# A change to a kernel

A Trainium2 kernel in raw Bass. Each change is traced through the code before it is run; then its result is given, and at the end why.

## The inputs

From the reference program:

~~~python
kernel_name = 'mk_adaln_d1_jaxref_r8_e04ca5'
~~~

The reference program's inputs, by name, type and shape:

~~~text
L0_attn_x: float32 [8, 256, 256]
L0_attn_qkv_w: float32 [768, 256]
L0_attn_proj_w: float32 [256, 256]
L0_attn_proj_b: float32 [256]
L0_ffn_gate_w: float32 [16, 256]
L0_ffn_w1: bfloat16 [16, 176, 256]
L0_ffn_w2: bfloat16 [16, 256, 176]
L0_ffn_w3: bfloat16 [16, 176, 256]
L0_ffn_sw1: bfloat16 [352, 256]
L0_ffn_sw2: bfloat16 [256, 352]
L0_ffn_sw3: bfloat16 [352, 256]
L0_c: float32 [8, 256]
L0_wmod: float32 [256, 1536]
~~~

## The kernel

This version passes the check below. Parts that the changes do not touch are left out, as marked.

~~~python
from contextlib import ExitStack
import concourse.bass as bass
import numpy as np
from concourse import mybir
F32 = mybir.dt.float32
I32 = mybir.dt.int32
BF16 = mybir.dt.bfloat16
ALU = mybir.AluOpType
ACT = mybir.ActivationFunctionType
AX = mybir.AxisListType
B, N, D = 8, 256, 256
T = B * N
P = 128
C = D // P
TT = T // P
U = N // P
HEADS, HD, WIN = 32, 8, 8
QB = 16
KB = 2 * QB
GH = 8
OC = GH * HD
G = D // OC
BL = P // QB
NBLK = G * GH
PADN = WIN + N + WIN
EPS = 1e-5
E, I, SI, TOPK = 16, 176, 352, 2
IH = I // 2
SK = -(-SI // P)
PARTS = 3
PB = 32 * PARTS
NS = T * TOPK // P + E
RING = 4
GT = 4
GROUPS = TT // GT
STAGE = 2 * C * 6 * D
REST = C * E * SI - STAGE
EARLY = TT - U
NONE = 8192
FC = {}
_w = 0
for _n, _k in (("ident", P), ("window", QB), ("octets", KB), ("nhalf", 2), ("rev", E), ("lane", P), ("tile", NS),
               ("turn", TOPK * TT), ("row1", 1), ("one", E)):
    FC[_n] = (_w, _w + _k)
    _w += _k
FCW = _w
BCW = P + U * BL * QB + 2 * P
def build(nc, x, wqkvT, projT, proj_b, cT, wmod, gateT, w13T, w2T, sw13T, sw2T, cf, cb, out):
    ctx = ExitStack()
    with ctx:
        def sb(name, shape, dt=F32):
            return ctx.enter_context(nc.sbuf_tensor(name, shape, dt))
        def sem(name):
            return ctx.enter_context(nc.semaphore(name))
        class Region:
            def __init__(self, tensor):
                self.tensor, self.at = tensor, 0
            def take(self, pattern, shape, dt=F32):
                n = int(np.prod([v for v in shape])) * (2 if dt == BF16 else 4) // 4
                v = self.tensor[:, self.at:self.at + n]
                self.at += n
                assert self.at <= self.tensor.shape[1]
                if dt != F32:
                    v = v.bitcast(dt)
                if len(shape) == 1:
                    return v
                names = pattern.split()
                return v.rearrange(f"p ({pattern}) -> p {pattern}", **dict(zip(names[1:], shape[1:])))
        first_region = sb("first_region", [P, C * 6 * D])
        setup = Region(first_region)
# ... lines 71 to 111 left out
        S = region[:, at:at + 2048].rearrange("p (u h q) -> p u h q", u=U, h=GH)
        PT = region[:, at + 2048:at + 4096].rearrange("p (u h q) -> p u h q", u=U, h=GH)
# ... lines 114 to 117 left out
        w13 = region[:, 0:C * E * SI].rearrange("p (c e i) -> p c e i", c=C, e=E)
        yk = region[:, 0:TOPK * TT * D].rearrange("p (k t d) -> p k t d", k=TOPK, t=TT)
        w2 = sb("w2", [IH, 2, E, D])
        OT = attn.take("u c t", (U, C, P,))
# ... lines 122 to 127 left out
        sw2 = sb("sw2", [P, SK, D])
        score = sb("score", [P, TT, E])
        cand = sb("cand", [P, TT, E])
        oh = sb("oh", [P, TOPK, TT, E])
        ohb = sb("ohb", [P, TT + 1, E], BF16)
        top = sb("top", [P, TOPK, TT])
        rtop = sb("rtop", [P, TOPK, TT])
        gatew = sb("gatew", [P, TOPK, TT])
        den = sb("den", [P, TT])
        cnt = sb("cnt", [P, 4, E])
        cnti = sb("cnti", [P, E], I32)
        pos = sb("pos", [P, TOPK * TT])
        posi = sb("posi", [P, 3, TOPK * TT], I32)
        posf = sb("posf", [P, 2, TOPK * TT])
        act_g = late.take("j t", (2, GT * P,))
        hid_g = late.take("j f t", (2, SK, GT * P,))
        yg = late.take("j d", (2, D,))
        lane_oh = [xT[:, k, 0:T // 2].bitcast(BF16).rearrange("p (t l) -> p t l", l=P) for k in range(TOPK)]
        tile_oh = late.take("k s", (TOPK * TT, NS,), BF16)
        val = late.take("k v s", (TOPK * TT, 2, NS,), BF16)
        owner = late.take("s e", (NS, E,))
        slot = sb("slot", [P, 4, NS])
# ... lines 150 to 160 left out
        nhalf = cft[:, FC["nhalf"][0]:FC["nhalf"][1]]
        rev, lane, tileno, turn, row1, one = (cft[:, FC[n][0]:FC[n][1]] for n in (
            "rev", "lane", "tile", "turn", "row1", "one"))
        identb = cbt[:, 0:P]
        before = cbt[:, BCW - 2 * P:BCW - P]
        onesb = cbt[:, BCW - P:BCW]
        addmask = cbt[:, P:P + U * BL * QB].rearrange("p (u b t) -> p u b t", u=U, t=QB)
        bank = [ctx.enter_context(nc.psum_tensor(f"bank{i}", [P, 1024], F32)) for i in range(4)]
        SP = [bank[0], bank[1]]
        ZP = [bank[2][:, u * 512:u * 512 + D].rearrange("p (c t) -> p c t", c=C) for u in range(U)]
        SM = [bank[2][:, u * 512 + D:u * 512 + 2 * D].rearrange("p (c t) -> p c t", c=C) for u in range(U)]
        M0 = bank[3][:, 0:512]
        M1 = bank[3][:, 512:1024]
        M = [M0, M1]
        MB = [M[u][:, 0:C * P].rearrange("p (c t) -> p c t", c=C) for u in range(U)]
        LG = M1[:, C * P:C * P + U * E].rearrange("p (u e) -> p u e", u=U)
        def SA(n):
            return bank[n % 2][:, 0:GT * P]
        def SB(n):
            return bank[n % 2][:, 512:512 + GT * P]
        UPS = 3
        def UP(s):
            k = s % UPS
            return bank[k // 2][:, (k % 2) * 512:(k % 2) * 512 + 2 * I]
        RTP = bank[1][:, 512:512 + C * P]
        def HT(s):
            return bank[2][0:IH, (s % 2) * 512:(s % 2) * 512 + 2 * P].rearrange("p (k t) -> p k t", t=P)
        def YP(s):
            return bank[3][:, (s % 2) * 512:(s % 2) * 512 + D]
        ranks = bank[2][:, 0:(TT + 1) * E]
        sitting = bank[2][:, 512:512 + 2 * NS]
        vd = nc.dram_tensor("vd", [2, PADN, D], F32, kind="Internal").ap()
        moddram = nc.dram_tensor("moddram", [B, 6 * D], F32, kind="Internal").ap()
        hslots = nc.dram_tensor("hslots", [NS * P, D], F32, kind="Internal").ap()
        hslots_t = hslots.rearrange("(s p) d -> p s d", p=P)
        yrows = nc.dram_tensor("yrows", [TOPK * T, D], F32, kind="Internal").ap()
        l2_st, l2_mv, l2_ve, l2_rs, l2_xn, l2_mu, l2_h = (sem("l2_" + n) for n in (
            "st", "mv", "ve", "rs", "xn", "mu", "h"))
        xT_p, xT_s, lg_p, lg_s = (sem(n) for n in ("xT_p", "xT_s", "lg_p", "lg_s"))
        ld_g, ld_sw, ld_w2, ld_ew, w_s = (sem(n) for n in ("ld_g", "ld_sw", "ld_w2", "ld_ew", "w_s"))
        su_p, su_s, su_m, sy_p, sy_s, sh_s = (sem("s" + n) for n in ("u_p", "u_s", "u_m", "y_p", "y_s", "h_s"))
        rt, ohb_s, early_p, rank_p, pos_s, row_w = (sem(n) for n in (
            "rt", "ohb_s", "early_p", "rank_p", "pos_s", "row_w"))
        row_z = sem("row_z")
        val_s, slot_p, who_s, exp_s = (sem(n) for n in ("val_s", "slot_p", "who_s", "exp_s"))
# ... lines 206 to 228 left out
        def wait(eng, s, v):
            if not (isinstance(v, int) and v <= 0):
                eng.wait_ge(s, v)
        def over(main):
            for it in range(B):
                main(it, it == 0, min(2, B - 1 - it))
        x_t = x.rearrange("(t p) d -> p t d", p=P)
        @block.sync
        def _(sp):
            sp.dma_start(cts[:, :, :], cT.rearrange("(c p) b -> p c b", p=P)).then_inc(ld_c, 16)
            wmod_t = wmod.rearrange("(c p) n -> p c n", p=P)
            def load_wmod(k):
                sp.dma_start(wms[:, :, k * 512:(k + 1) * 512], wmod_t[:, :, k * 512:(k + 1) * 512]).then_inc(ld_wm[k], 16)
            def load_x(b):
                sp.dma_start(xs[:, U * b:U * b + U, :], x_t[:, U * b:U * b + U, :]).then_inc(ld_x[b], 16)
# ... lines 244 to 252 left out
            def spread_q(b):
                wait(sp, q_s, b + 1)
                wait(sp, s_p, U * b)
                for h in range(GH):
                    sp.dma_start(qbd[h:P:GH, :, h, :], qT[h:P:GH, :, :]).then_inc(q_e, 16)
            def values_out(b):
                wait(sp, v_s, b + 1)
                wait(sp, v_e, 16 * G * (b - 1))
                sp.dma_start(vd[b % 2, WIN:WIN + N].rearrange("(u p) d -> p u d", p=P), vS[:, :, :]).then_inc(v_w, 16)
            def values_in(b):
                wait(sp, v_w, 16 * (b + 1))
                wait(sp, z_p, U * b)
                for o in range(G):
                    rows = vd[b % 2, :, OC * o:OC * (o + 1)]
                    sp.dma_start(vbd[KB * o:KB * (o + 1), :, o, :],
                                 bass.AP(rows.tensor, rows.offset, [[D, KB], [QB * D, N // QB], [1, OC]])).then_inc(v_e, 16)
            def modulation(b):
                wait(sp, l2_h, b - 1)
                wait(sp, mod_ld, 16 * b)
                sp.dma_start(modb[:, b % 2, :], moddram[b, 2 * D:5 * D].partition_broadcast(P)).then_inc(mod_ld, 16)
# ... lines 273 to 292 left out
            def load_rows(s):
                if s == 0:
                    sp.wait_ge(row_w, 16 * TOPK * TT)
                if s == 0:
                    sp.wait_ge(sy_p, TT)
                wait(sp, rT_p, s - RING + 1)
                sp.dma_start(rows[:, s % RING, :], hslots[P * s:P * s + P]).then_inc(fetch[s % RING], 16)
            for s in range(NS):
                load_rows(s)
            y_t = yrows.rearrange("(k b u p) d -> b p k u d", k=TOPK, u=U, p=P)
            sp.wait_ge(y_p, NS)
            for k in range(RING):
                sp.wait_ge(put[k], 16 * (NS // RING))
            for b in range(B):
                for k in range(TOPK):
                    sp.dma_start(yk[:, k, U * b:U * b + U, :], y_t[b, :, k]).then_inc(ld_y[b], 16)
            out_t = out.rearrange("(b u p) d -> b p u d", u=U, p=P)
# ... lines 310 to 314 left out
        def _(gp):
# ... lines 316 to 320 left out
            gp.memset(ones_row[:, :], 1.0)
            gp.memset(ohb[:, :, :], 0.0).then_inc(pads, 1)
            gp.memset(zeros[:, :], 0.0).then_inc(pads, 1)
            gp.memset(expert[:, :], 0).then_inc(pads, 1)
            def load_shared():
                gp.dma_start(sw13[:, :, :], sw13T).then_inc(ld_sw, 16)
                gp.dma_start(sw2[:, :, :], sw2T).then_inc(ld_sw, 16)
            def load_second(k):
                for e in range(0, E, E // 2):
                    gp.dma_start(w2[:, k, e:e + E // 2, :], w2T[:, k, e:e + E // 2, :]).then_inc(ld_w2, 16)
            gp.wait_ge(ld_w, 64)
            def rstd1(b):
                wait(gp, ln_ve, b + 1)
                gp.tensor_tensor(rstd[:, :], ve[:, :], nhalf, ALU.pow).then_inc(ln_rs, 1)
            def rstd2(b):
                wait(gp, l2_ve, b + 1)
                gp.tensor_tensor(rstd2s[:, :], ve2[:, :], nhalf, ALU.pow).then_inc(l2_rs, 1)
            def modulated(b):
                wait(gp, l2_xn, b + 1)
                wait(gp, mod_ld, 16 * (b + 1))
                gp.tensor_tensor(h2[:, :, :], h2[:, :, :],
                                 modb[:, b % 2, 2 * D:3 * D].unsqueeze(1).to_broadcast([P, U, D]), ALU.mult).then_inc(l2_mu, 1)
                wait(gp, l2_mu, b + 1)
                gp.tensor_tensor(hx[:, U * b:U * b + U, :], h2[:, :, :],
                                 modb[:, b % 2, D:2 * D].unsqueeze(1).to_broadcast([P, U, D]), ALU.add).then_inc(l2_h, 1)
            def main(it, first, after):
                if not first:
                    modulated(it - 1)
                if after > 1:
                    rstd1(it + 2)
                if it == 0:
                    load_shared()
                elif it < 3:
                    load_second(it - 1)
                rstd2(it)
# ... lines 356 to 359 left out
            def place_rows(k, t):
                gp.indirect_dma_start(hslots, bass.IndirectOffsetOnAxis(ap=posi[:, 0, k * TT + t:k * TT + t + 1], axis=0),
                                      hx[:, t, :], None).then_inc(row_w, 16)
            gp.wait_ge(row_z, 16 * B)
            for k in range(TOPK):
                gp.wait_ge(pos_s, k + 1)
                for t in range(TT):
                    place_rows(k, t)
            def give(s):
                if s == 0:
                    gp.wait_ge(who_s, 2)
                wait(gp, yo_s, s + 1)
                gp.indirect_dma_start(yrows, bass.IndirectOffsetOnAxis(ap=sloti[:, s:s + 1], axis=0),
                                      yo[:, s % RING, :], None, bounds_check=TOPK * T - 1,
                                      oob_is_err=False).then_inc(put[s % RING], 16)
            for s in range(NS):
                give(s)
            for b in range(B):
                gp.wait_ge(f_b, b + 1)
                v = yk[:, 0, U * b:U * b + U, :]
                gp.tensor_tensor(v, v, gbb[:, b, :].unsqueeze(1).to_broadcast([P, U, D]),
                                 ALU.mult).then_inc(f_c, 1)
        @block.scalar
        def _(act):
# ... lines 384 to 393 left out
            def scaled_h(b):
                wait(act, hT_p, b + 1)
                if b == 0:
                    act.wait_ge(modT_s, 1)
                for c in range(C):
                    last = act.activation(hT[:, c, :], M0[:, c * N:(c + 1) * N], ACT.Identity,
                                          scale=modT[:, 2 + c, b:b + 1], bias=modT[:, c, b:b + 1])
                last.then_inc(hT_s, 1)
            def keep_q(b):
                wait(act, q_p, b + 1)
                wait(act, q_e, 16 * GH * b)
                act.activation(qT[:, :, :].rearrange("p c n -> p (c n)"), M1, ACT.Copy).then_inc(q_s, 1)
            def keep_k(b):
                wait(act, k_p, b + 1)
                if b == 0:
                    act.wait_ge(pads, 2)
                wait(act, s_p, U * b)
                act.activation(kT[:, :, WIN:WIN + N], M0.rearrange("p (c n) -> p c n", c=C), ACT.Copy).then_inc(k_s, 1)
            def keep_v(b):
                wait(act, v_p, b + 1)
                wait(act, v_w, 16 * b)
                act.activation(vS[:, :, :].rearrange("p u d -> p (u d)"), M1, ACT.Copy).then_inc(v_s, 1)
            def turned_h(b):
                wait(act, xT_p, b + 1)
                if b == 0:
                    act.wait_ge(mod_st, 16)
                for u in range(U):
                    t = U * b + u
                    last = act.activation(xT[:, :, t * P:(t + 1) * P], MB[u], ACT.Copy)
                last.then_inc(xT_s, 1)
            def gate_exp(b):
                wait(act, lg_p, b + 1)
                act.activation(score[:, U * b:U * b + U, :], LG, ACT.Exp, scale=-1.0).then_inc(lg_s, 1)
            def exponent(it, u):
                n = U * it + u
                wait(act, pt_p, n + 1)
                wait(act, z_p, n - U + 1)
                act.activation(PT[:, u].rearrange("p h q -> p (h q)"), SP[u][:, :], ACT.Exp).then_inc(pt_s, 1)
            def main(it, first, after):
                if after:
                    scaled_h(it + 1)
                    keep_q(it + 1)
                exponent(it, 0)
                if after:
                    keep_k(it + 1)
                exponent(it, 1)
                if after:
                    keep_v(it + 1)
                if not first:
                    turned_h(it - 1)
                    gate_exp(it - 1)
                if it == 0:
                    act.wait_ge(pads, 7)
                slots = slice(it * (NS // B), (it + 1) * (NS // B))
                act.dma_start(hslots_t[:, slots], zeros[:, :].unsqueeze(1).to_broadcast([P, NS // B, D])).then_inc(row_z, 16)
                if it == 1:
                    act.wait_ge(mod_p, 3)
                    act.dma_start(staged[:, :], w13T[:, 0:STAGE]).then_inc(ld_ew, 16)
            scaled_h(0)
            keep_q(0)
            keep_k(0)
            keep_v(0)
            over(main)
            def silu_g(n):
                p = SI - (SK - 1) * P if n % SK == SK - 1 else P
                wait(act, su_p, n + 1)
                wait(act, su_m, n - 1)
                act.activation(act_g[0:p, n % 2, :], SA(n)[0:p], ACT.Silu).then_inc(su_s, 1)
            w13f = region[:, 0:C * E * SI]
            def widen(at, n, k, of):
                m = n // of
                act.activation(w13f[:, at + k * m:at + (k + 1) * m], staged[:, k * m:(k + 1) * m],
                               ACT.Copy).then_inc(w_s, 1)
            silu_g(0)
            silu_g(1)
            turned_h(B - 1)
            gate_exp(B - 1)
            silu_g(2)
            act.wait_ge(z_p, TT)
            act.wait_ge(ld_ew, 16)
            for n in range(3, SK * GROUPS):
                silu_g(n)
                if n < 7:
                    widen(0, STAGE, n - 3, 4)
                if n == 7:
                    act.wait_ge(w_s, 4)
                    act.dma_start(staged[:, 0:REST], w13T[:, STAGE:]).then_inc(ld_ew, 16)
            act.wait_ge(ld_ew, 32)
            for k in range(4):
                widen(STAGE, REST, k, 4)
            def silu(s):
                wait(act, up_p, s + 1)
                wait(act, hid_s, s - 1)
                act.activation(act_s[:, s % 2, :], UP(s)[:, 0:I], ACT.Silu).then_inc(silu_s, 1)
            def turned_hidden(s):
                wait(act, ht_p, s + 1)
                wait(act, y_p, s - 1)
                act.activation(hT2[0:IH, s % 2], HT(s), ACT.Copy).then_inc(ht_s, 1)
            def result(s):
                wait(act, y_p, s + 1)
                wait(act, put[s % RING], 16 * (s // RING))
                act.activation(yo[:, s % RING, :], YP(s), ACT.Copy).then_inc(yo_s, 1)
            silu(0)
            silu(1)
            for s in range(NS):
                turned_hidden(s)
                if s + 2 < NS:
                    silu(s + 2)
# ... lines 502 to 504 left out
            for b in range(B):
                act.wait_ge(ld_y[b], 16 * TOPK)
                for u in range(U):
                    last = act.activation(yk[:, 0, U * b + u], yk[:, 0, U * b + u], ACT.Copy,
# ... lines 509 to 511 left out
        def _(dve):
            def stats(xt, k):
                for u in range(U):
                    last = dve.bn_stats(bst[:, u], xt(u))
                last.then_inc(ln_st, 1)
                wait(dve, ln_st, k)
                for u in range(U):
                    last = dve.bn_aggr(mv[:, u], bst[:, u])
                last.then_inc(ln_mv, 1)
                wait(dve, ln_mv, k)
                dve.tensor_scalar(ve[:, :], mv[:, :, 1], EPS, None, ALU.add).then_inc(ln_ve, 1)
            def ln1_stats(b):
                dve.wait_ge(ld_x[b], 16)
                stats(lambda u: xs[:, U * b + u, :], b + 1)
            def ln1_apply(b):
                wait(dve, ln_rs, b + 1)
                wait(dve, hT_p, b)
                for u in range(U):
                    last = dve.tensor_scalar(xn[:, u], xs[:, U * b + u, :], mv[:, u, 0:1], rstd[:, u:u + 1],
                                             ALU.subtract, ALU.mult)
                last.then_inc(ln_xn, 1)
            dve.wait_ge(c_exp, 1)
            dve.tensor_scalar(csig[:, :, :], csig[:, :, :], 1.0, None, ALU.add).then_inc(c_den, 1)
            dve.wait_ge(c_den, 1)
            dve.reciprocal(csig[:, :, :], csig[:, :, :]).then_inc(c_inv, 1)
            dve.wait_ge(c_inv, 1)
            dve.tensor_tensor(cts[:, :, :], cts[:, :, :], csig[:, :, :], ALU.mult).then_inc(c_silu, 1)
            dve.wait_ge(mod_p, 1)
            dve.tensor_copy(modrow[:, 0:D], bank[0][0:B, 0:D])
            dve.tensor_scalar(modrow[:, D:2 * D], bank[0][0:B, D:2 * D], 1.0, None, ALU.add).then_inc(mod_c, 1)
            ln1_stats(0)
            ln1_apply(0)
# ... lines 544 to 548 left out
            dve.tensor_copy(modrow[:, 2 * D:4 * D], bank[0][0:B, 512:1024])
            dve.tensor_scalar(modrow[:, 4 * D:5 * D], bank[1][0:B, 0:D], 1.0, None, ALU.add)
            dve.tensor_copy(modrow[:, 5 * D:6 * D], bank[1][0:B, D:2 * D]).then_inc(mod_r, 1)
            dve.wait_ge(mod_r, 1)
            for i, k in enumerate((2, 5)):
                g = modrow[:, k * D:(k + 1) * D]
                dve.tensor_scalar(gtmp[:, i], g, 0.0, 2.0, ALU.is_ge, ALU.mult)
                last = dve.scalar_tensor_tensor(gtmp[:, 2 + i], g, -1.0, g, ALU.mult, ALU.max)
            last.then_inc(g_sgn, 1)
            dve.wait_ge(g_sgn, 1)
            dve.tensor_scalar(gtmp[:, 0:2], gtmp[:, 0:2], -1.0, None, ALU.add)
            dve.tensor_scalar(gtmp[:, 2:4], gtmp[:, 2:4], 0.25, None, ALU.max).then_inc(g_abs, 1)
            dve.wait_ge(g_abs, 1)
            for i, k in enumerate((2, 5)):
                last = dve.tensor_tensor(modrow[:, k * D:(k + 1) * D], gtmp[:, i], gtmp[:, 2 + i], ALU.mult)
            last.then_inc(g_fin, 1)
            def by_window(it, u):
                n = U * it + u
                wait(dve, s_p, n + 1)
                wait(dve, pt_p, n - U + 1)
                dve.tensor_tensor(S[:, u].rearrange("p h (b t) -> p h b t", t=QB),
                                  SP[u][:, :].rearrange("p (b h t) -> p h b t", b=BL, h=GH),
                                  window.unsqueeze(1).unsqueeze(1).to_broadcast([P, GH, BL, QB]), ALU.mult).then_inc(s_m, 1)
            def less_maximum(it, u):
                n = U * it + u
                wait(dve, st_p, n + 1)
                sv = SP[u][:, :].rearrange("p (k j) -> p k j", j=KB)
                dve.tensor_reduce(mx[:, u], sv, AX.X, ALU.max).then_inc(s_mx, 1)
                wait(dve, s_mx, n + 1)
                dve.tensor_tensor(S[:, u].rearrange("p h (o j) -> p (h o) j", j=KB), sv,
                                  mx[:, u, :].unsqueeze(2).to_broadcast([P, NBLK, KB]), ALU.subtract).then_inc(s_sub, 1)
            def over_sum(it, u):
                n = U * it + u
                wait(dve, z_p, n + 1)
                dve.reciprocal(rsum[:, u], SM[u]).then_inc(z_r, 1)
                wait(dve, z_r, n + 1)
                wait(dve, pr_p, n - U + 1)
                dve.tensor_tensor(OT[:, u], ZP[u], rsum[:, u], ALU.mult).then_inc(o_s, 1)
            def residual(it, u):
                n = U * it + u
                wait(dve, pr_p, n + 1)
                wait(dve, mod_ld, 16 * (it + 1))
                dve.tensor_tensor(ao[:, u], SP[u][:, 512:512 + D], modb[:, it % 2, 0:D], ALU.mult).then_inc(ga_s, 1)
                wait(dve, ga_s, n + 1)
                dve.tensor_tensor(xs[:, n, :], xs[:, n, :], ao[:, u], ALU.add).then_inc(x1_s, 1)
            def ln2_stats(it):
                wait(dve, x1_s, U * it + U)
                for u in range(U):
                    last = dve.bn_stats(bst2[:, u], xs[:, U * it + u, :])
                last.then_inc(l2_st, 1)
                wait(dve, l2_st, it + 1)
                for u in range(U):
                    last = dve.bn_aggr(mv2[:, u], bst2[:, u])
                last.then_inc(l2_mv, 1)
                wait(dve, l2_mv, it + 1)
                dve.tensor_scalar(ve2[:, :], mv2[:, :, 1], EPS, None, ALU.add).then_inc(l2_ve, 1)
            def ln2_apply(it):
                wait(dve, l2_rs, it + 1)
                wait(dve, l2_h, it)
                for u in range(U):
                    last = dve.tensor_scalar(h2[:, u], xs[:, U * it + u, :], mv2[:, u, 0:1], rstd2s[:, u:u + 1],
                                             ALU.subtract, ALU.mult)
                last.then_inc(l2_xn, 1)
            def main(it, first, after):
                less_maximum(it, 0)
                by_window(it, 1)
                if not first:
                    ln2_apply(it - 1)
                less_maximum(it, 1)
                if after > 1:
                    ln1_stats(it + 2)
                over_sum(it, 0)
                if after > 1:
                    ln1_apply(it + 2)
                residual(it, 0)
                over_sum(it, 1)
                if after:
                    by_window(it + 1, 0)
                residual(it, 1)
                ln2_stats(it)
            dve.wait_ge(ld_pb, 16 * PARTS)
            dve.tensor_copy(pb3[:, :], pb[:, :]).then_inc(pb_s, 1)
            for k in range(1, PARTS):
                dve.wait_ge(pb_s, 2 * k - 1)
                for q in range(k, PARTS):
                    a = slice(32 * q, 32 * q + 32)
                    last = dve.tensor_tensor(pb[a, :], pb[a, :], pb3[a, :], ALU.subtract)
                last.then_inc(pb_s, 1)
                dve.wait_ge(pb_s, 2 * k)
                for q in range(k, PARTS):
                    a = slice(32 * q, 32 * q + 32)
                    last = dve.tensor_copy(pb3[a, :], pb[a, :])
                last.then_inc(pb_s, 1)
            by_window(0, 0)
            over(main)
            ln2_apply(B - 1)
            links = [0]
            def link(ins):
                links[0] += 1
                ins.then_inc(rt, 1)
                dve.wait_ge(rt, links[0])
            TK = TOPK * TT
            def chances(a, z):
                link(dve.tensor_scalar(score[:, a:z], score[:, a:z], 1.0, None, ALU.add))
                link(dve.reciprocal(score[:, a:z], score[:, a:z]))
            def pick(k, a, z):
                n = [P, z - a, E]
                revb = rev.unsqueeze(1).to_broadcast(n)
                link(dve.tensor_reduce(top[:, k, a:z], score[:, a:z], AX.X, ALU.max))
                link(dve.tensor_tensor(cand[:, a:z], score[:, a:z], top[:, k, a:z].unsqueeze(2).to_broadcast(n),
                                       ALU.is_equal))
                link(dve.tensor_tensor(cand[:, a:z], cand[:, a:z], revb, ALU.mult))
                link(dve.tensor_reduce(rtop[:, k, a:z], cand[:, a:z], AX.X, ALU.max))
                link(dve.tensor_tensor(oh[:, k, a:z], rtop[:, k, a:z].unsqueeze(2).to_broadcast(n), revb, ALU.is_equal))
                if k == 0:
                    link(dve.scalar_tensor_tensor(score[:, a:z], oh[:, 0, a:z], -2.0, score[:, a:z], ALU.mult, ALU.add))
            def chosen(a, z):
                dve.tensor_tensor(ohb[:, a:z, :], oh[:, 0, a:z], oh[:, 1, a:z], ALU.add).then_inc(ohb_s, 1)
            def gates():
                link(dve.tensor_tensor(den[:, :], top[:, 0], top[:, 1], ALU.add))
                link(dve.reciprocal(den[:, :], den[:, :]))
                dve.tensor_tensor(gatew[:, :, :], top[:, :, :], den[:, :].unsqueeze(1).to_broadcast([P, TOPK, TT]),
                                  ALU.mult)
            def first_tiles():
                dve.wait_ge(rank_p, 1)
                link(dve.tensor_scalar(cnti[:, :], ranks[:, TT * E:TT * E + E], float(P - 1), None, ALU.add))
                link(dve.tensor_scalar(cnti[:, :], cnti[:, :], P.bit_length() - 1, None, ALU.arith_shift_right))
                link(dve.tensor_copy(cnt[:, 0], cnti[:, :]))
                link(dve.tensor_tensor_scan(cnt[:, 1], one, cnt[:, 0], 0.0, ALU.mult, ALU.add))
                link(dve.tensor_tensor(cnt[:, 2], cnt[:, 1], cnt[:, 0], ALU.subtract))
                link(dve.tensor_scalar(cnt[:, 3], cnt[:, 2], float(P), None, ALU.mult))
                link(dve.tensor_tensor(cand[:, :, :], ranks[:, 0:TT * E].rearrange("p (t e) -> p t e", e=E),
                                       cnt[:, 3].unsqueeze(1).to_broadcast([P, TT, E]), ALU.add))
            def places(k):
                a = slice(k * TT, (k + 1) * TT)
                link(dve.tensor_tensor(oh[:, k], oh[:, k], cand[:, :, :], ALU.mult))
                link(dve.tensor_reduce(pos[:, a], oh[:, k], AX.X, ALU.add))
                dve.tensor_copy(posi[:, 0, a], pos[:, a]).then_inc(pos_s, 1)
            def owners():
                link(dve.tensor_tensor(owner[:, :, :], tileno.unsqueeze(2).to_broadcast([P, NS, E]),
                                       cnt[:, 1].unsqueeze(1).to_broadcast([P, NS, E]), ALU.is_ge))
                link(dve.tensor_reduce(slot[:, 0], owner[:, :, :], AX.X, ALU.add))
                dve.tensor_scalar(expert[:, 1:NS + 1], slot[:, 0], float(E - 1), None, ALU.min).then_inc(exp_s, 1)
            def lanes():
                dve.wait_ge(pos_s, TOPK)
                link(dve.tensor_scalar(posi[:, 1], posi[:, 0], P - 1, None, ALU.bitwise_and))
                link(dve.tensor_scalar(posi[:, 2], posi[:, 0], P.bit_length() - 1, None, ALU.arith_shift_right))
                link(dve.tensor_copy(posf[:, :, :], posi[:, 1:3]))
            def lane_onehot(k):
                wait(dve, su_p, SK * GROUPS // 2)
                dve.tensor_tensor(lane_oh[k], lane.unsqueeze(1).to_broadcast([P, TT, P]),
                                  posf[:, 0, k * TT:(k + 1) * TT].unsqueeze(2).to_broadcast([P, TT, P]), ALU.is_equal)
            def tile_onehot():
                link(dve.tensor_tensor(tile_oh[:, :, :], tileno.unsqueeze(1).to_broadcast([P, TK, NS]),
                                       posf[:, 1].unsqueeze(2).to_broadcast([P, TK, NS]), ALU.is_equal))
                dve.tensor_tensor(val[:, :, 0], tile_oh[:, :, :], turn.unsqueeze(2).to_broadcast([P, TK, NS]), ALU.mult)
                dve.tensor_scalar(val[:, :, 1], tile_oh[:, :, :], row1, None, ALU.mult).then_inc(val_s, 1)
            def who():
                dve.wait_ge(slot_p, 1)
                dve.tensor_copy(slot[:, 0:2], sitting.rearrange("p (k s) -> p k s", k=2)).then_inc(who_s, 1)
                dve.wait_ge(who_s, 1)
                link(dve.scalar_tensor_tensor(slot[:, 2], slot[:, 0], float(P), slot[:, 1], ALU.mult, ALU.add))
                link(dve.tensor_scalar(slot[:, 3], slot[:, 1], 0.0, float(NONE), ALU.is_equal, ALU.mult))
                dve.scalar_tensor_tensor(sloti[:, :], slot[:, 2], -1.0, slot[:, 3], ALU.add, ALU.add).then_inc(who_s, 1)
            def times_b(n):
                p = SI - (SK - 1) * P if n % SK == SK - 1 else P
                g, f = divmod(n, SK)
                wait(dve, su_s, n + 1)
                wait(dve, sy_p, GT * (g - 1))
                dve.tensor_tensor(hid_g[0:p, g % 2, f, :], act_g[0:p, n % 2, :], SB(n)[0:p], ALU.mult).then_inc(su_m, 1)
            def base(t):
                wait(dve, sy_p, t + 1)
                dve.tensor_tensor(yg[:, t % 2, :], YP(t), gbb[:, t // U, :], ALU.mult).then_inc(sy_s, 1)
                wait(dve, sy_s, t + 1)
                dve.tensor_tensor(xs[:, t, :], xs[:, t, :], yg[:, t % 2, :], ALU.add).then_inc(sh_s, 1)
            def bases(g):
                for t in range(GT * g, GT * g + GT):
                    base(t)
            dve.wait_ge(ld_gb, 16)
            times_b(0)
            dve.wait_ge(lg_s, B - 1)
            chances(0, EARLY)
            pick(0, 0, EARLY)
            times_b(1)
            pick(1, 0, EARLY)
            chosen(0, EARLY)
            times_b(2)
            dve.wait_ge(lg_s, B)
            dve.wait_ge(early_p, 1)
            chances(EARLY, TT)
            for k in range(TOPK):
                pick(k, EARLY, TT)
            chosen(EARLY, TT)
            times_b(3)
            first_tiles()
            places(0)
            times_b(4)
            places(1)
            times_b(5)
            bases(0)
            times_b(6)
            owners()
            bases(1)
            times_b(7)
            lanes()
            lane_onehot(0)
            times_b(8)
            lane_onehot(1)
            times_b(9)
            bases(2)
            times_b(10)
            tile_onehot()
            times_b(11)
            bases(3)
            who()
            gates()
            def rows_turned(s):
                wait(dve, rT_p, s + 1)
                wait(dve, up_p, s - 1)
                dve.tensor_copy(rT[:, s % 2].rearrange("p c t -> p (c t)"), RTP).then_inc(rT_s, 1)
            def hidden(s):
                wait(dve, silu_s, s + 1)
                wait(dve, ht_p, s - 1)
                dve.tensor_tensor(hid[:, s % 2, :], act_s[:, s % 2, :], UP(s)[:, I:2 * I], ALU.mult).then_inc(hid_s, 1)
            def finish(b):
                dve.wait_ge(f_c, b + 1)
                v = xs[:, U * b:U * b + U, :]
                dve.tensor_tensor(v, v, yk[:, 0, U * b:U * b + U, :], ALU.add).then_inc(f_d, 1)
            rows_turned(0)
            rows_turned(1)
            hidden(0)
            rows_turned(2)
            for s in range(NS):
                if s + 1 < NS:
                    hidden(s + 1)
                if s + 3 < NS:
                    rows_turned(s + 3)
            for b in range(B):
                dve.wait_ge(f_a, b + 1)
                for u in range(U):
                    k = U * b + u
                    last = dve.scalar_tensor_tensor(yk[:, 0, k], yk[:, 1, k], gatew[:, 1, k:k + 1], yk[:, 0, k],
                                                    ALU.mult, ALU.add)
                last.then_inc(f_b, 1)
                if b:
                    finish(b - 1)
            finish(B - 1)
        @block.tensor
        def _(pe):
            pe.wait_ge(c_silu, 1)
            def modulate(j):
                pe.wait_ge(ld_wm[j], 16)
                o = bank[j // 2][0:B, (j % 2) * 512:(j % 2 + 1) * 512]
                for c in range(C):
                    last = pe.matmul(o, cts[:, c, :], wms[:, c, j * 512:(j + 1) * 512], start=c == 0, stop=c == C - 1)
                last.then_inc(mod_p, 1)
# ... lines 805 to 810 left out
            def turn_x(b):
                wait(pe, ln_xn, b + 1)
                wait(pe, k_s, b)
                wait(pe, xT_s, b - 2)
                wait(pe, lg_s, b - 2)
                for c in range(C):
                    for u in range(U):
                        last = pe.transpose(M0[:, c * N + u * P:c * N + (u + 1) * P],
                                            xn[:, u, c * P:(c + 1) * P], ident)
                last.then_inc(hT_p, 1)
            def product(o, off, done):
                for c in range(C):
                    for k in range(C):
                        last = pe.matmul(o[:, c * N:(c + 1) * N], wqkv[:, k, off + c * P:off + (c + 1) * P],
                                         hT[:, k, :], start=k == 0, stop=k == C - 1)
                last.then_inc(done, 1)
            def make_q(b):
                wait(pe, hT_s, b + 1)
                wait(pe, v_s, b)
                product(M1, 0, q_p)
            def make_k(b):
                product(M0, D, k_p)
            def make_v(b):
                wait(pe, q_s, b + 1)
                for u in range(U):
                    for k in range(C):
                        last = pe.matmul(M1[:, u * D:(u + 1) * D], hT[:, k, u * P:(u + 1) * P],
                                         wqkv[:, k, 2 * D:3 * D], start=k == 0, stop=k == C - 1)
                last.then_inc(v_p, 1)
            def scores(it, u):
# ... lines 841 to 844 left out
                for turn in range(2):
                    for o in range(G):
                        half = (o + turn) % 2
                        pe.matmul(SP[u][KB * o:KB * (o + 1), half * 512:(half + 1) * 512], identb[:, KB * o:KB * (o + 1)],
                                  addmask[:, u, 4 * half:4 * half + 4].unsqueeze(2).to_broadcast([P, 4, GH, QB]),
                                  start=True, stop=False, skip_group_check=True)
                    for k in range(BL // 2):
# ... lines 852 to 860 left out
            def turn_s(it, u):
                wait(pe, s_m, U * it + u + 1)
                for h in range(GH):
                    last = pe.transpose(SP[u][:, h * P:(h + 1) * P], S[:, u, h, :], ident)
                last.then_inc(st_p, 1)
            def turn_p(it, u):
                wait(pe, s_sub, U * it + u + 1)
                for h in range(GH):
                    last = pe.transpose(SP[u][:, h * P:(h + 1) * P], S[:, u, h, :], ident)
                last.then_inc(pt_p, 1)
# ... lines 871 to 886 left out
            def project(it, u):
                n = U * it + u
                wait(pe, o_s, n + 1)
                if n == 0:
                    pe.wait_ge(pb_s, 2 * PARTS - 1)
                o = SP[u][:, 512:512 + D]
                pe.matmul(o, ones_row[:, :], pb3[:, :], start=True, stop=False)
                for c in range(C):
                    last = pe.matmul(o, OT[:, u, c, :], wpj[:, c, :], start=False, stop=c == C - 1)
                last.then_inc(pr_p, 1)
            def turn_h(b):
                wait(pe, l2_h, b + 1)
                wait(pe, k_s, min(b + 3, B))
                wait(pe, v_s, min(b + 3, B))
                wait(pe, xT_s, b)
                wait(pe, lg_s, b)
                for u in range(U):
                    for c in range(C):
                        last = pe.transpose(MB[u][:, c, :], hx[:, U * b + u, c * P:(c + 1) * P], ident)
                last.then_inc(xT_p, 1)
            def gate(b):
                wait(pe, xT_s, b + 1)
                if b == 0:
                    pe.wait_ge(ld_g, 16)
                for u in range(U):
                    t = U * b + u
                    for c in range(C):
                        last = pe.matmul(LG[:, u], xT[:, c, t * P:(t + 1) * P], gws[:, c, :], start=c == 0, stop=c == C - 1)
                last.then_inc(lg_p, 1)
            def main(it, first, after):
                if after:
                    turn_x(it + 1)
                scores(it, 1)
                if after:
                    make_q(it + 1)
                turn_p(it, 0)
                turn_s(it, 1)
                if after:
                    make_k(it + 1)
                times_v(it, 0)
                turn_p(it, 1)
                if after:
                    make_v(it + 1)
                project(it, 0)
                if not first:
                    turn_h(it - 1)
                times_v(it, 1)
                if after:
                    scores(it + 1, 0)
                if not first:
                    gate(it - 1)
                project(it, 1)
                if after:
                    turn_s(it + 1, 0)
            turn_x(0)
# ... lines 942 to 949 left out
            over(main)
            def up_shared(n):
                g, f = divmod(n, SK)
                p = SI - (SK - 1) * P if f == SK - 1 else P
                wait(pe, su_m, n - 1)
                for half, o in enumerate((SA(n), SB(n))):
                    for c in range(C):
                        last = pe.matmul(o[0:p], sw13[:, c, half * SI + f * P:half * SI + f * P + p],
                                         xT[:, c, g * GT * P:(g + 1) * GT * P], start=c == 0, stop=c == C - 1)
                last.then_inc(su_p, 1)
            def down_shared(g):
                wait(pe, su_m, SK * (g + 1))
                for i in range(GT):
                    wait(pe, sy_s, GT * g + i - 1)
                    for f in range(SK):
                        p = SI - (SK - 1) * P if f == SK - 1 else P
                        last = pe.matmul(YP(i), hid_g[0:p, g % 2, f, i * P:(i + 1) * P], sw2[0:p, f, :],
                                         start=f == 0, stop=f == SK - 1)
                    last.then_inc(sy_p, 1)
            def rank(a, z):
                if a == 0:
                    pe.wait_ge(pads, 6)
                    pe.wait_ge(ohb_s, 1)
                    pe.matmul(ranks, before, ohb[:, :, :].rearrange("p t e -> p (t e)"), start=True, stop=False,
                              skip_group_check=True)
                else:
                    pe.wait_ge(ohb_s, 2)
                    pe.matmul(ranks[:, a * E:z * E], before, ohb[:, a:z, :].rearrange("p t e -> p (t e)"),
                              start=False, stop=False, skip_group_check=True)
                for t in range(a, z):
                    last = pe.matmul(ranks[:, (t + 1) * E:(TT + 1) * E].rearrange("p (t e) -> p t e", e=E), onesb,
                                     ohb[:, t, :].unsqueeze(1).to_broadcast([P, TT - t, E]), start=False,
                                     stop=t == TT - 1, skip_group_check=True)
                last.then_inc(early_p if a == 0 else rank_p, 1)
            def sitters():
                pe.wait_ge(val_s, 1)
                for k in range(TOPK * TT):
                    last = pe.matmul(sitting, lane_oh[k // TT][:, k % TT, :], val[:, k].rearrange("p v s -> p (v s)"),
                                     start=k == 0, stop=k == TOPK * TT - 1)
                last.then_inc(slot_p, 1)
            pe.wait_ge(ld_sw, 32)
            pe.wait_ge(ga_s, TT)
            up_shared(0)
            up_shared(1)
            rank(0, EARLY)
            up_shared(2)
            turn_h(B - 1)
            gate(B - 1)
            up_shared(3)
            up_shared(4)
            rank(EARLY, TT)
            up_shared(5)
            pe.wait_ge(lg_s, B)
            down_shared(0)
            up_shared(6)
            down_shared(1)
            up_shared(7)
            up_shared(8)
            up_shared(9)
            down_shared(2)
            up_shared(10)
            up_shared(11)
            sitters()
            down_shared(3)
            def turn_rows(s):
                wait(pe, fetch[s % RING], 16 * (s // RING + 1))
                wait(pe, rT_s, s)
                for c in range(C):
                    last = pe.transpose(RTP[:, c * P:(c + 1) * P], rows[:, s % RING, c * P:(c + 1) * P], ident)
                last.then_inc(rT_p, 1)
            held = [pe.alloc_register(f"expert_of_tile{k}") for k in range(RING)]
            later = [pe.alloc_register(f"expert_of_late_tile{k}") for k in range(RING)]
            experts = [None] * NS
            def load_experts(i):
                regs = (held, later)[i % 2]
                pe.reg_load(regs, expert[0:1, 1 + RING * i:1 + RING * (i + 1)])
                experts[RING * i:RING * (i + 1)] = [pe.snap(r, min_val=0, max_val=E - 1) for r in regs]
            def up(s):
                wait(pe, rT_s, s + 1)
                wait(pe, hid_s, s - UPS + 1)
                for c in range(C):
                    last = pe.matmul(UP(s), rT[:, s % 2, c, :], w13[:, c, bass.ds(experts[s], 1), :],
                                     start=c == 0, stop=c == C - 1)
                last.then_inc(up_p, 1)
            def turn_hidden(s):
                wait(pe, hid_s, s + 1)
                wait(pe, ht_s, s - 1)
                for k in range(2):
                    last = pe.transpose(HT(s)[:, k, :], hid[:, s % 2, k * IH:(k + 1) * IH], ident)
                last.then_inc(ht_p, 1)
            def down(s):
                wait(pe, ht_s, s + 1)
                wait(pe, yo_s, s - 1)
                for k in range(2):
                    last = pe.matmul(YP(s), hT2[0:IH, s % 2, k, :], w2[:, k, bass.ds(experts[s], 1), :],
                                     start=k == 0, stop=k == 1)
                last.then_inc(y_p, 1)
# ... lines 1047 to 1067 left out
_OUT = (B, N, D)
def kernel(**inputs):
# ... lines 1070 to 1075 left out
    t, j = np.arange(QB), np.arange(KB)
    d = j[:, None] - WIN - t[None, :]
    inside = (d >= -WIN) & (d < WIN)
    m = np.where(inside, (WIN - np.abs(d) / 2.0) / WIN * HD ** -0.5, 1.0)
    cf = np.zeros((P, FCW), np.float32)
    cf[:, slice(*FC["ident"])] = np.eye(P)
    cf[:, slice(*FC["window"])] = np.tile(m, (G, 1))
    cf[:, slice(*FC["octets"])] = (row // KB)[:, None] == (np.arange(KB) // HD)[None, :]
    cf[:, slice(*FC["nhalf"])] = -0.5
    cf[:, slice(*FC["rev"])] = E - np.arange(E)
    cf[:, slice(*FC["lane"])] = row
    cf[:, slice(*FC["tile"])] = np.arange(NS)
    cf[:, slice(*FC["turn"])] = np.arange(TOPK * TT)
    cf[:, slice(*FC["row1"])] = row[:, None] + 1
    cf[:, slice(*FC["one"])] = 1.0
    cb = np.zeros((P, BCW), np.float32)
    cb[:, 0:P] = np.eye(P)
    cb[:, BCW - 2 * P:BCW - P] = row[:, None] < row[None, :]
    cb[:, BCW - P:] = 1.0
    key = QB * np.arange(U * BL)[:, None] + j[None, :] - WIN
    ok = inside[:, None, :] & ((key >= 0) & (key < N)).T[:, :, None]
    cb[:, P:P + U * BL * QB] = np.tile(np.where(ok, 0.0, -1e30).reshape(KB, -1), (G, 1))
    cb = cb.astype(ml_dtypes.bfloat16)
# ... lines 1099 to 1125 left out
    args = {k: nc.dram_tensor(k, v.shape, mybir.dt.from_np(v.dtype), kind="ExternalInput").ap()
            for k, v in arrays.items()}
    out = nc.dram_tensor("out", (T, D), F32, kind="ExternalOutput").ap()
# ... lines 1129 to 1132 left out
~~~

## The check

Each version is built for the chip and then run in the instruction-level simulator with its race detector on. The run must end, and the outputs must be finite and agree with the reference within bounds. A version can fail by a data race, a semaphore race, a deadlock, NaN or inf, wrong values, a read of memory that it has not written, or a refusal by the build. The simulator fills memory that was never written with NaN and refuses most reads of bytes that still belong to an earlier tile.

## Change 1, to the kernel above

~~~diff
--- before.py
+++ after.py
@@ -35,7 +35,7 @@
 GROUPS = TT // GT
 STAGE = 2 * C * 6 * D
 REST = C * E * SI - STAGE
-EARLY = TT - U
+EARLY = TT - 2 * U
 NONE = 8192
 FC = {}
 _w = 0
@@ -465,8 +465,8 @@
                 act.activation(w13f[:, at + k * m:at + (k + 1) * m], staged[:, k * m:(k + 1) * m],
                                ACT.Copy).then_inc(w_s, 1)
             silu_g(0)
+            turned_h(B - 1)
             silu_g(1)
-            turned_h(B - 1)
             gate_exp(B - 1)
             silu_g(2)
             act.wait_ge(z_p, TT)
@@ -609,6 +609,28 @@
                     last = dve.tensor_scalar(h2[:, u], xs[:, U * it + u, :], mv2[:, u, 0:1], rstd2s[:, u:u + 1],
                                              ALU.subtract, ALU.mult)
                 last.then_inc(l2_xn, 1)
+            links = [0]
+            def link(ins):
+                links[0] += 1
+                ins.then_inc(rt, 1)
+                dve.wait_ge(rt, links[0])
+            TK = TOPK * TT
+            def chances(a, z):
+                link(dve.tensor_scalar(score[:, a:z], score[:, a:z], 1.0, None, ALU.add))
+                link(dve.reciprocal(score[:, a:z], score[:, a:z]))
+            def pick(k, a, z):
+                n = [P, z - a, E]
+                revb = rev.unsqueeze(1).to_broadcast(n)
+                link(dve.tensor_reduce(top[:, k, a:z], score[:, a:z], AX.X, ALU.max))
+                link(dve.tensor_tensor(cand[:, a:z], score[:, a:z], top[:, k, a:z].unsqueeze(2).to_broadcast(n),
+                                       ALU.is_equal))
+                link(dve.tensor_tensor(cand[:, a:z], cand[:, a:z], revb, ALU.mult))
+                link(dve.tensor_reduce(rtop[:, k, a:z], cand[:, a:z], AX.X, ALU.max))
+                link(dve.tensor_tensor(oh[:, k, a:z], rtop[:, k, a:z].unsqueeze(2).to_broadcast(n), revb, ALU.is_equal))
+                if k == 0:
+                    link(dve.scalar_tensor_tensor(score[:, a:z], oh[:, 0, a:z], -2.0, score[:, a:z], ALU.mult, ALU.add))
+            def chosen(a, z):
+                dve.tensor_tensor(ohb[:, a:z, :], oh[:, 0, a:z], oh[:, 1, a:z], ALU.add).then_inc(ohb_s, 1)
             def main(it, first, after):
                 less_maximum(it, 0)
                 by_window(it, 1)
@@ -617,9 +639,16 @@
                 less_maximum(it, 1)
                 if after > 1:
                     ln1_stats(it + 2)
+                if after == 0:
+                    dve.wait_ge(lg_s, B - 2)
+                    chances(0, EARLY)
+                    pick(0, 0, EARLY)
                 over_sum(it, 0)
                 if after > 1:
                     ln1_apply(it + 2)
+                if after == 0:
+                    pick(1, 0, EARLY)
+                    chosen(0, EARLY)
                 residual(it, 0)
                 over_sum(it, 1)
                 if after:
@@ -642,28 +671,6 @@
             by_window(0, 0)
             over(main)
             ln2_apply(B - 1)
-            links = [0]
-            def link(ins):
-                links[0] += 1
-                ins.then_inc(rt, 1)
-                dve.wait_ge(rt, links[0])
-            TK = TOPK * TT
-            def chances(a, z):
-                link(dve.tensor_scalar(score[:, a:z], score[:, a:z], 1.0, None, ALU.add))
-                link(dve.reciprocal(score[:, a:z], score[:, a:z]))
-            def pick(k, a, z):
-                n = [P, z - a, E]
-                revb = rev.unsqueeze(1).to_broadcast(n)
-                link(dve.tensor_reduce(top[:, k, a:z], score[:, a:z], AX.X, ALU.max))
-                link(dve.tensor_tensor(cand[:, a:z], score[:, a:z], top[:, k, a:z].unsqueeze(2).to_broadcast(n),
-                                       ALU.is_equal))
-                link(dve.tensor_tensor(cand[:, a:z], cand[:, a:z], revb, ALU.mult))
-                link(dve.tensor_reduce(rtop[:, k, a:z], cand[:, a:z], AX.X, ALU.max))
-                link(dve.tensor_tensor(oh[:, k, a:z], rtop[:, k, a:z].unsqueeze(2).to_broadcast(n), revb, ALU.is_equal))
-                if k == 0:
-                    link(dve.scalar_tensor_tensor(score[:, a:z], oh[:, 0, a:z], -2.0, score[:, a:z], ALU.mult, ALU.add))
-            def chosen(a, z):
-                dve.tensor_tensor(ohb[:, a:z, :], oh[:, 0, a:z], oh[:, 1, a:z], ALU.add).then_inc(ohb_s, 1)
             def gates():
                 link(dve.tensor_tensor(den[:, :], top[:, 0], top[:, 1], ALU.add))
                 link(dve.reciprocal(den[:, :], den[:, :]))
@@ -726,42 +733,36 @@
                     base(t)
             dve.wait_ge(ld_gb, 16)
             times_b(0)
-            dve.wait_ge(lg_s, B - 1)
-            chances(0, EARLY)
-            pick(0, 0, EARLY)
             times_b(1)
-            pick(1, 0, EARLY)
-            chosen(0, EARLY)
+            dve.wait_ge(lg_s, B)
+            chances(EARLY, TT)
+            pick(0, EARLY, TT)
+            pick(1, EARLY, TT)
+            chosen(EARLY, TT)
             times_b(2)
-            dve.wait_ge(lg_s, B)
-            dve.wait_ge(early_p, 1)
-            chances(EARLY, TT)
-            for k in range(TOPK):
-                pick(k, EARLY, TT)
-            chosen(EARLY, TT)
-            times_b(3)
             first_tiles()
             places(0)
+            times_b(3)
+            places(1)
             times_b(4)
-            places(1)
+            owners()
             times_b(5)
+            lanes()
             bases(0)
             times_b(6)
-            owners()
+            lane_onehot(0)
+            times_b(7)
+            lane_onehot(1)
             bases(1)
-            times_b(7)
-            lanes()
-            lane_onehot(0)
             times_b(8)
-            lane_onehot(1)
+            tile_onehot()
             times_b(9)
             bases(2)
             times_b(10)
-            tile_onehot()
             times_b(11)
+            gates()
             bases(3)
             who()
-            gates()
             def rows_turned(s):
                 wait(dve, rT_p, s + 1)
                 wait(dve, up_p, s - 1)
@@ -991,19 +992,19 @@
             pe.wait_ge(ga_s, TT)
             up_shared(0)
             up_shared(1)
+            turn_h(B - 1)
             rank(0, EARLY)
+            gate(B - 1)
             up_shared(2)
-            turn_h(B - 1)
-            gate(B - 1)
+            rank(EARLY, TT)
             up_shared(3)
             up_shared(4)
-            rank(EARLY, TT)
-            up_shared(5)
             pe.wait_ge(lg_s, B)
             down_shared(0)
+            up_shared(5)
             up_shared(6)
+            up_shared(7)
             down_shared(1)
-            up_shared(7)
             up_shared(8)
             up_shared(9)
             down_shared(2)
~~~

### Trace

1. The diff in order.
 - `EARLY` goes from 14 to 12 (TT=16, U=2). It feeds the slices of `score`, `cand`, `oh`, `top`, `rtop`, `ohb` and the `rank` calls on `ranks` (bank[2], columns 0:272).
 - Scalar queue: `turned_h(B - 1)` moves ahead of `silu_g(1)`.
 - Vector: `link`, `chances`, `pick`, `chosen` are defined earlier. `main` with `after == 0` (it=7) gains a wait `lg_s >= B - 2`, then `chances`, `pick(0)`, and later `pick(1)`, `chosen` for tiles 0:12.
 - Vector tail: the order of `times_b`, `places`, `owners`, `lanes`, `bases`, `lane_onehot`, `tile_onehot`, `gates` changes. The waits `lg_s >= B - 1` and `early_p >= 1` go.
 - Tensor tail: `turn_h(B - 1)` comes before `rank(0, EARLY)`, `gate(B - 1)` before `up_shared(2)`, `rank(EARLY, TT)` before `up_shared(3)`, `up_shared(5)` after `down_shared(0)`, `up_shared(7)` before `down_shared(1)`.

2. Do tiles 0:12 of `score` exist when the Vector queue starts on them at it=7? `gate_exp(b)` writes tiles 2b and 2b+1 and increments `lg_s`. Value 6 means b=0..5, tiles 0..11. `gate_exp(6)` runs in the Scalar queue's main(7) and writes tiles 12 and 13, disjoint bytes. `gate_exp(5)` stands in main(6), so the wait for 6 needs nothing that the Vector queue issues later. The first loop trip with `after == 0` is it=7 only, so `chosen` runs once there and `ohb_s` becomes 1.

3. Is the `ohb` write ordered after the memset? The gpsimd queue does `gp.memset(ohb[:, :, :], 0.0).then_inc(pads, 1)`. The Scalar queue waits `pads` 7 in main(0), before `gate_exp(0)` in main(1), so the `lg_s` wait carries that order to the Vector queue, given that 7 covers the memsets. Each `pick` step goes through `link`, which increments `rt` and waits for its own count; the interleaved `over_sum` and `residual` touch other buffers.

4. `rank(0, EARLY)` reads all 17 rows of `ohb` in its first matmul, while `chosen(EARLY, TT)` writes rows 12:16. The removed `early_p` wait used to hold that write back. Does anything else? The Vector queue waits `lg_s >= 8`, which comes from `gate_exp(7)`, which waits `lg_p` 8, incremented by the last matmul of `gate(7)`. `gate(7)` now follows `rank(0, EARLY)` on the Tensor queue, and the Trainium skill's TensorE page states that matmuls start and complete in program order. The rank matmuls have therefore finished before rows 12:16 change.

5. Does the `ranks` group survive the split at 12? Call one opens it with `start=True` in bank[2] and adds t=0..11; call two adds t=12..15 with `start=False`. Between them come `gate(7)` in bank[3] and `up_shared(2)` in bank[0] only. No other start lands in bank[2], so its bits stay set.

6. Tensor and Scalar handshakes at the head of the tail. `turn_h(7)` waits `l2_h` 8, supplied by `ln2_apply(7)` and `modulated(7)`. `turned_h(7)` follows `silu_g(0)`, which needs only `su_p` 1. `gate(7)` waits `xT_s` 8, then `silu_g(1)` and `gate_exp(7)` run. `up_shared(2)` waits `su_m` 1 from `times_b(0)`. `rank(EARLY, TT)` waits `ohb_s` 2, given by the Vector queue after `times_b(1)` and `lg_s` 8. All are met. `first_tiles` then gets `rank_p` 1.

7. Continuing: `up_shared(3)` waits `su_m` 2, `up_shared(4)` waits `su_m` 3 from `times_b(2)`. `lg_s` 8 is in. Then `down_shared(0)` begins, waiting `su_m` 3, which holds. Its inner loop has `wait(pe, sy_s, GT * g + i - 1)`:
 - i=0: value -1, skipped by the helper.
 - i=1: value 0, skipped.
 - i=2: value 1, a real wait.
 `sy_s` is incremented in `base(t)`: `dve.tensor_tensor(yg[:, t % 2, :], YP(t), ...).then_inc(sy_s, 1)`. Value 1 requires `base(0)`, inside `bases(0)`.

8. Where does `bases(0)` stand on the Vector queue? The new order is `times_b(2)`, `first_tiles`, `places(0)`, `times_b(3)`, `places(1)`, `times_b(4)`, `owners`, `times_b(5)`, `lanes`, `bases(0)`. `times_b(5)` does `wait(dve, su_s, n + 1)`, that is `su_s >= 6`. The sixth increment is from `silu_g(5)`, which does `wait(act, su_p, n + 1)`, `su_p >= 6`. The sixth `su_p` comes from `up_shared(5)`. `up_shared(5)` is now issued on the Tensor queue after `down_shared(0)`, whose third pass is blocked. By then `su_p` is 5 (n=0..4), `su_s` reaches 5, `su_m` reaches 5, and nothing else moves them.

9. Is the cycle real? Tensor holds at `sy_s >= 1`; Vector holds at `su_s >= 6`; Scalar holds at `su_p >= 6`; the increment lies behind Tensor's own wait. In the earlier code `up_shared(5)` preceded `down_shared(0)`, so `times_b(5)` could finish and `bases(0)` could run. The increments of `sy_s`, `su_s` and `su_p` are all in printed functions of these queues, and the left-out lines of `scores` and `times_v` belong to the attention part. The cycle closes on every schedule.

10. Remaining places, briefly. `down_shared(1)` waits `sy_s` 3 at its first pass, and at i=2 waits `sy_s` 5, `base(4)` in `bases(1)`, which follows `times_b(7)`; `up_shared(7)` is now ahead of it, so that pair is consistent. `lane_onehot(0)` overwrites the first half of `xT`, tokens of groups 0 and 1, and waits `su_p` 6, which covers n=0..5. `gates` only moves ahead of `bases(3)` and `who` and still precedes the `finish` loop, and its inputs `top` are complete.

11. Weighing: the removed `early_p` wait is covered by program order through `gate(7)`, and the earlier start of the picks is covered by `lg_s`. The wait cycle between `down_shared(0)` and `times_b(5)` is certain and does not depend on timing. No race was found ahead of it. The forecast is that the queues stop with Tensor, Vector and Scalar waiting on one another.

Verdict before the run: it deadlocks (chance of passing: 2 in 100).

### Result

The version deadlocked.

~~~text
DeadlockException: Deadlock detected!
simulate(): machine quiescent with 44 timeline(s) still parked — deadlock:
  core 0 I-2070: parked on SemWait { wait: SyncWait { sync_type: semaphore, id: 117, ant_name: Some("su_s"), wait_mode: sem_ge_imm, wait_value: Some(6), wait_reg: None }, receive_overhead_ns: 7 }
  core 0 I-245: parked on SemWait { wait: SyncWait { sync_type: semaphore, id: 119, ant_name: Some("sy_p"), wait_mode: sem_ge_imm, wait_value: Some(16), wait_reg: None }, receive_overhead_ns: 0 }
  core 0 I-5103: parked on SemWait { wait: SyncWait { sync_type: semaphore, id: 120, ant_name: Some("sy_s"), wait_mode: sem_ge_imm, wait_value: Some(1), wait_reg: None }, receive_overhead_ns: 29 }
[cut]
~~~

## Trying a fix

Step 8 found this fault. The message's `su_s` 6 is the Vector wait in `times_b(5)`, and its `sy_s` 1 is the Tensor wait in `down_shared(0)` at i=2. `sy_p` 16 is `load_rows(0)`, a consequence. The message is cut, so Scalar's wait is not shown. `up_shared(5)` must precede `down_shared(0)`.

~~~diff
--- before.py
+++ after.py
@@ -1001,6 +1001,6 @@
             up_shared(4)
             pe.wait_ge(lg_s, B)
+            up_shared(5)
             down_shared(0)
-            up_shared(5)
             up_shared(6)
             up_shared(7)
~~~

`up_shared(5)` needs `su_m` 4, which `times_b(3)` gives without any `bases`. Then `su_p` 6, `silu_g(5)`, `times_b(5)` and `bases(0)` follow, so `sy_s` 1 arrives. The later pairs also fit: `up_shared(7)` precedes `down_shared(1)`, and `up_shared(9)` precedes `down_shared(2)`. The remaining risk is a race or slot conflict in the earlier picks or reordered tail, hidden until now; the printed waits cover those that can be traced. Chance of passing: 90 in 100.

The patched version passed the check.

The run confirms that the patched order ends and passes; it was not run on a chip. The patch cures the cycle, since `up_shared(5)` no longer stands behind the `sy_s` wait. It gives up that one line of the reordering and keeps the rest. The "must precede" written before the patch is too strong: by the printed waits, `bases(0)` ahead of `times_b(5)` on the Vector queue would also break the cycle.

## Why change 1 failed

The deciding rule comes from the code: each queue meets its waits in issue order, so an increment behind a wait cannot satisfy it. Before the change the Vector queue also ran `times_b(5)` ahead of `bases(0)`, and the issue order of the Tensor queue protected that. A chip would hang too, though not run: the Trainium skill's page on debugging hangs names unsatisfiable semaphore waits as a cause.

The trace in hindsight. The forecast was right, and by the real cause. Steps 7 and 8 decided it. Step 9's third holder, Scalar, follows from the code but is not in the printed part of the message.

Step 10 misstates one thing: "overwrites the first half of `xT`". `lane_onehot(0)` writes `xT[:, 0, 0:T // 2]`, the first half of chunk c=0 only; the first half of chunk c=1 is `lane_onehot(1)`'s.

The patched version leaves the removed `early_p` wait out and passes, which agrees with step 4 in the simulator. Step 9 mentions the left-out parts of `scores` and `times_v` but does not rest on them.

To carry over. When work is reordered on one queue against another queue, take each semaphore wait that is not met already, and check that everything the other queue runs before the awaited increment can finish without work queued behind that wait.
